# A change to a kernel

A Trainium2 kernel in raw Bass. Each change is traced through the code before it is run; then its result is given, and at the end why.

## The inputs

From the reference program:

~~~python
kernel_name = 'mk_flamingo_gated_d2_seqx_r8_606c4e'
~~~

The reference program's inputs, by name, type and shape:

~~~text
x: float32 [128, 64, 128]
ctx_1024: float32 [128, 64, 128]
mask_1x1xSxS2_ff0: float32 [1, 1, 64, 64]
mask_BxS2_bk1: bool [128, 64]
g_xattn: float32 [2]
g_ffn: float32 [2]
L0_xattn_Wq: float32 [128, 128]
L0_xattn_bq: float32 [128]
L0_xattn_Wk: float32 [128, 128]
L0_xattn_bk: float32 [128]
L0_xattn_Wv: float32 [128, 128]
L0_xattn_bv: float32 [128]
L0_xattn_Wo: float32 [128, 128]
L0_xattn_bo: float32 [128]
L0_ffn_router_w: float32 [8, 128]
L0_ffn_w_fc: float32 [8, 128, 512]
L0_ffn_b_fc: float32 [8, 512]
L0_ffn_w_proj: float32 [8, 512, 128]
L0_ffn_b_proj: float32 [8, 128]
L1_xattn_Wq: float32 [128, 128]
L1_xattn_bq: float32 [128]
L1_xattn_Wk: float32 [128, 128]
L1_xattn_bk: float32 [128]
L1_xattn_Wv: float32 [128, 128]
L1_xattn_bv: float32 [128]
L1_ffn_W1: float32 [512, 128]
L1_ffn_b1: float32 [512]
L1_ffn_W2: float32 [128, 512]
L1_ffn_b2: float32 [128]
~~~

## The kernel

This version passes the check below. Parts that the changes do not touch are left out, as marked.

~~~python
from contextlib import ExitStack
import concourse.bass as bass
from concourse import mybir
ALU = mybir.AluOpType
ACT = mybir.ActivationFunctionType
AX_X = mybir.AxisListType.X
F32 = mybir.dt.float32
F32R = mybir.dt.float32r
BF16 = mybir.dt.bfloat16
U8 = mybir.dt.uint8
U32 = mybir.dt.uint32
P = 128
BATCH, SEQ, DM = 128, 64, 128
NTOK = BATCH * SEQ
TILES = NTOK // P
QUAD = 4
SUPERS = TILES // QUAD
ST = QUAD * P
HEADS, DH = 16, 8
GROUPS = HEADS // 2
# ... lines 21 to 26 left out
EXPERTS = 8
REGION = NTOK + RT
ETILES = (2 * NTOK + EXPERTS * (RT - 1)) // RT
RW = DM + 4
SPARE = ETILES - 2 * NTOK // RT
PADDED = EXPERTS + SPARE
MAGIC = 12582912.0
HID = 512
CHUNKS = HID // P
CT = 2 * QUAD
NCH = TILES // CT
RING = 4
# ... lines 39 to 45 stand in the diff
    tokens_to, weights_to, ball, tables, ends = (g[n] for n in ("tokens_to", "weights_to", "ball", "tables", "ends"))
    wq, wk, wv, wo, bv, bo = (sb(f"a_{n}", [P, DM], F32) for n in ("wq", "wk", "wv", "wo", "bv", "bo"))
    bq, bk = (sb(f"a_{n}", [P, 1], F32) for n in ("bq", "bk"))
    mask = sb("a_mask", [P, SEQ], F32)
    ctx_in = sb("a_ctx_in", [P, CTX_RING, QUAD, DM], F32)
    diff1, var1, nmr = (sb(f"a_{n}", [P, TILES], F32) for n in ("diff1", "var1", "nmr"))
    xn = sb("a_xn", [P, 2, QUAD, DM], F32)
    xn_t = sb("a_xn_t", [P, ST], F32)
    ctx_t = sb("a_ctx_t", [P, ST], F32)
# ... lines 55 to 59 left out
    probs = sb("a_probs", [P, 4, HEADS, SEQ], F32)
    top = sb("a_top", [P, 4, HEADS], F32)
    probs_t = sb("a_probs_t", [P, 2, GROUPS, P], F32)
    rsum = sb("a_rsum", [P, HEADS], F32)
    heads = sb("a_heads", [P, HEADS, DH], F32)
    heads_t = sb("a_heads_t", [P, P], F32)
    gated = sb("a_gated", [P, QUAD, DM], F32)
    TE = [P, CT, EXPERTS]
    rw = sb("r_rw", [EXPERTS, DM], F32)
    rw_t = sb("r_rw_t", [P, EXPERTS], F32)
    bias_rows = sb("r_bias_rows", [EXPERTS * (CHUNKS + 1), P], F32)
# ... lines 71 to 73 left out
    mv = sb("r_mv", [P, TILES, 2], F32)
# ... lines 75 to 77 left out
    logits, work, order, earlier = (sb(f"r_{n}", TE, F32) for n in ("logits", "work", "order", "earlier"))
    hot = sb("r_hot", [P, 2, CT, EXPERTS], F32)
# ... lines 80 to 83 left out
    before, ones = (sb(f"r_{n}", [P, P], BF16) for n in ("before", "ones"))
    total, upto, resets = (sb(f"r_{n}", [P, EXPERTS, CT + 1], F32) for n in ("total", "upto", "resets"))
    base, count, ntile, tile_end, skip = (sb(f"r_{n}", [P, EXPERTS], F32)
# ... lines 87 to 90 left out
    wk1, wv1, bv1 = (sb(f"n_{n}", [P, DM], F32) for n in ("wk1", "wv1", "bv1"))
# ... lines 92 to 94 left out
    ps_s = ctx.enter_context(nc.psum_tensor("a_ps_s", [P, BANDS, 2, QUAD, SEQ], F32))
    ps_pt = [ctx.enter_context(nc.psum_tensor(f"a_ps_pt{j}", [P, 4, P], F32)) for j in range(2)]
    ps_1 = ctx.enter_context(nc.psum_tensor("a_ps_1", [P, QUAD, P], F32))
    ps_o = ctx.enter_context(nc.psum_tensor("a_ps_o", [P, 512], F32))
    x_in = [sem(f"x_in{n}") for n in range(len(X_LOADS))]
    raw_in = [sem(f"r_raw_in{u}") for u in range(2)]
    sent = [sem(f"r_sent{r}") for r in range(RING)]
    loaded = [sem(f"a_loaded{b}") for b in range(CTX_RING)]
    keys_out, values_out = ([sem(f"n_{n}_out{u}") for u in range(2)] for n in ("keys", "values"))
# ... lines 104 to 114 stand in the diff
     ids, ends_ready, table_step, tables_ready, padded) = (sem("r_" + n) for n in (
         "rw_in", "bias_in", "consts", "const_step", "resets_set", "mv_ready", "var2_ready", "rstd2_ready", "nmr2_ready", "row_ready",
         "x2t_ps", "x2t_sb", "l_ps", "l_sb", "small_ps", "small_sb", "hi_done", "lo_done", "weights_out", "first_pick",
         "second_pick", "ratio_ready", "cn_ps", "placed", "gate_set", "ids", "ends_ready", "table_step", "tables_ready",
         "padded"))
    (kv_in, k1_ps, k1_sb, v1_ps, v1_raw, v1_sb) = (sem("n_" + n) for n in (
        "kv_in", "k1_ps", "k1_sb", "v1_ps", "v1_raw", "v1_sb"))
    FIRST_OPS, SECOND_OPS, PLACE_OPS, GATE_OPS = 5, 8, 7, 4
    CONSTS = 10
# ... lines 124 to 132 stand in the diff
        return bank[:].rearrange("p a b -> p (a b)")
    def exps_of(t):
        return 2 * min(t + 1, TILES)
    def rows_sent(c):
        return 16 * 2 * CT * (c // RING + 1)
    def padding(eng, n, first):
        for columns, src in ((slice(0, DM), zeros[:].unsqueeze(1).broadcast_to([P, RT // P, DM])),
# ... lines 140 to 147 left out
    def _(sp):
        def load_x(n):
            first, end = X_LOADS[n]
            sp.dma_start(x_sb[:, first:end, :], x_view[:, first:end, :]).then_inc(x_in[n], 16)
        def load_ctx(n):
            if n >= CTX_RING:
                sp.wait_ge(ct_ps, n - CTX_RING + 1)
# ... lines 155 to 159 left out
        def store_values(v):
            sp.wait_ge(v1_sb, v + 1)
            sp.dma_start(g["values"][:, QUAD * v:QUAD * v + QUAD, :], values1[:, v % 2]).then_inc(values_out[v % 2], 16)
# ... lines 163 to 170 left out
        for n, name in enumerate(("g_xattn", "g_ffn")):
            sp.dma_start(tg[:, 2 * n:2 * n + 2], d[name].partition_broadcast(P)).then_inc(gates_in, 16)
        for dst, name in ((wv, "Wv"), (wo, "Wo")):
# ... lines 174 to 187 left out
        sp.dma_start(bias_rows[EXPERTS * CHUNKS:, :], d["L0_ffn_b_proj"]).then_inc(bias_in, 16)
# ... lines 189 to 226 left out
        sp.wait_ge(weights_out, 16 * EXPERTS)
# ... lines 228 to 231 left out
    def _(pool):
        pool.memset(ident[:], 0.0).then_inc(ident_step, 1)
        pool.wait_ge(ident_step, 1)
        pool.affine_select(out=ident[:], in_=ident[:], compare_op=ALU.not_equal, fill=1.0, base=0,
# ... lines 236 to 239 left out
        for u in range(2):
            for r in range(2):
                column = vals[u][SEQ * r:SEQ * r + SEQ].rearrange("p t b (g w) -> p (t b g) w", w=2 * VW)
# ... lines 243 to 247 left out
        pool.tensor_scalar(bo[:], bo[:], tg[:, 0:1], None, ALU.mult).then_inc(bo_set, 1)
        pool.wait_ge(bo_set, 1)
        def routing_consts(nth):
# ... lines 251 to 263 left out
            if nth == 2:
                pool.iota(order[:], pattern=[[0, CT], [-1, EXPERTS]], base=EXPERTS, channel_multiplier=0,
# ... lines 266 to 268 left out
                pool.iota(base[:], pattern=[[REGION, EXPERTS]], base=0, channel_multiplier=0,
                          allow_small_or_imprecise_dtypes=True).then_inc(consts, 1)
                pool.iota(total[:, :, 0], pattern=[[REGION, EXPERTS]], base=0, channel_multiplier=0,
# ... lines 272 to 275 left out
                    pool.iota(every[:, :, k, DM], pattern=[[2 * P, RING * CT]], base=k, channel_multiplier=2,
                              allow_small_or_imprecise_dtypes=True).then_inc(ids, 1)
                    pool.memset(every[:, :, k, DM + 2:RW], 0.0).then_inc(ids, 1)
        for s in STEPS:
# ... lines 280 to 285 stand in the diff
                    if m == 0:
                        pool.wait_ge(consts, 2)
                    pool.tensor_tensor(rstd2[:, four], mv[:, four, 1], power[:, 0], ALU.add).then_inc(var2_ready, 1)
                    pool.wait_ge(var2_ready, m + 1)
                    pool.tensor_tensor(rstd2[:, four], rstd2[:, four], power[:, 1], ALU.pow).then_inc(rstd2_ready, 1)
                if there(t - 4, TILES) and j % 2:
                    pool.wait_ge(y_sb, t - 3)
                    if j == 1:
# ... lines 294 to 303 stand in the diff
                if j == 0 and s % 2 == 0 and RING <= c < NCH:
                    pool.wait_ge(sent[c % RING], rows_sent(c - RING))
                    pool.tensor_scalar(rows[:, c % RING, :, :, DM], rows[:, c % RING, :, :, DM],
                                       2.0 * P * CT * RING, 1.0, ALU.add, ALU.mult).then_inc(ids, 1)
# ... lines 308 to 321 left out
    @block.scalar
    def _(act):
        def spread_keys(n, heads_of):
# ... lines 325 to 335 stand in the diff
        def copy_context(n):
            act.wait_ge(ct_ps, n + 1)
            act.activation(ctx_t[:], flat(ps_1), ACT.Copy).then_inc(ct_sb, 1)
        def copy_x(n):
            act.wait_ge(xt_ps, n + 1)
            act.activation(xn_t[:], flat(ps_pt[0]), ACT.Copy).then_inc(xt_sb, 1)
        def queries(n):
            if n >= 2:
                act.wait_ge(s_ps, n * 2 - 2)
            act.wait_ge(q_ps, n + 1)
            act.activation(q_t[:, n % 2], flat(ps_pt[0]), ACT.Identity, bias=bq[:, 0:1], scale=DH ** -0.5)\
                .then_inc(q_sb, 1)
        def std(tiles, nth):
            act.wait_ge(var_ready, nth + 1)
# ... lines 350 to 356 stand in the diff
        act.wait_ge(k_ps, 1)
        spread_keys(0, (0, 1))
        copy_x(0)
# ... lines 360 to 376 stand in the diff
            act.activation(keys1[:, v % 2], band(1), ACT.Identity, bias=bk1[:, 0:1]).then_inc(k1_sb, 1)
# ... lines 378 to 387 stand in the diff
            for h in range(2):
                act.wait_ge(pt_ps, t * 2 - 3 + h)
# ... lines 390 to 396 stand in the diff
            if m // 2 >= RING:
                act.wait_ge(sent[r], rows_sent(m // 2 - RING))
            for k in ks:
                t2 = QUAD * m + k
                act.activation(rows[:, r, QUAD * (m % 2) + k, :, 0:DM],
                               x_sb[:, t2].unsqueeze(1).broadcast_to([P, 2, DM]), ACT.Identity,
                               bias=nmr2[:, t2:t2 + 1], scale=rstd2[:, t2:t2 + 1]).then_inc(row_ready, 1)
        def copy_small():
            act.wait_ge(small_ps, 2)
            act.activation(rw_t[:], ps_pt[0][:, 0, 0:EXPERTS], ACT.Copy).then_inc(small_sb, 1)
            act.activation(ball[:, :, 0:CHUNKS], ps_pt[0][:, 1, 0:EXPERTS * CHUNKS]
                           .rearrange("p (e a) -> p e a", e=EXPERTS), ACT.Copy).then_inc(small_sb, 1)
            act.activation(ball[:, :, CHUNKS], ps_pt[0][:, 1, EXPERTS * CHUNKS:EXPERTS * (CHUNKS + 1)], ACT.Copy)\
                .then_inc(small_sb, 1)
        def copy_x2(m):
# ... lines 412 to 414 left out
            act.activation(x2_t[:], ps_pt[0][:], ACT.Copy).then_inc(x2t_sb, 1)
        def high_parts(e):
# ... lines 417 to 420 left out
            act.activation(hi, raw[:, e % 2], ACT.Copy).then_inc(hi_done, 1)
# ... lines 422 to 424 left out
                act.wait_ge(gate_set, GATE_OPS * c)
            act.activation(ratio[:], diff[:], ACT.Exp).then_inc(ratio_ready, 1)
        for s in STEPS:
# ... lines 428 to 470 stand in the diff
        for e in range(1, EXPERTS, 2):
            padding_of(act, e)
    @block.tensor
    def _(pe):
        def scores(j, u):
            for t in range(2):
                for i in range(BANDS):
                    for b in range(2):
                        at = slice(P * (j + t) + SEQ * b, P * (j + t) + SEQ * b + SEQ)
                        quarter = slice(32 * i, 32 * i + 32)
                        mm = pe.matmul(ps_s[SEQ * b:SEQ * b + SEQ, i, t], q_t[quarter, u, at], spread[quarter, u, :, at],
                                       start=True, stop=True)
            return mm
        def transpose_context(n):
# ... lines 485 to 487 left out
            for k in range(QUAD):
                mm = pe.transpose(ps_1[:, k], ctx_in[:, n % CTX_RING, k, :], ident[:])
            mm.then_inc(ct_ps, 1)
        def transpose_x(n):
            pe.wait_ge(xn_ready, QUAD * n + QUAD)
            for k in range(QUAD):
                mm = pe.transpose(ps_pt[0][:, k], xn[:, n % 2, k, :], ident[:])
            mm.then_inc(xt_ps, 1)
        def keys(n):
            pe.wait_ge(ct_sb, n + 1)
            pe.matmul(flat(ps_1), wk[:], ctx_t[:], start=True, stop=True).then_inc(k_ps, 1)
        def queries(n):
            pe.wait_ge(xt_sb, n + 1)
            pe.matmul(flat(ps_pt[0]), wq[:], xn_t[:], start=True, stop=True).then_inc(q_ps, 1)
        def values(n):
            pe.wait_ge(k_sb, n * 4 + 4)
# ... lines 504 to 524 stand in the diff
        pe.wait_ge(k_in, 32)
        keys(0)
        transpose_x(0)
        pe.wait_ge(q_in, 32)
        queries(0)
        pe.wait_ge(w_in, 16 * 6)
        values(0)
        def small_transposes(t):
            pe.wait_ge(rw_in, 16)
            pe.wait_ge(bias_in, 32)
            rows_of_bias = EXPERTS * (CHUNKS + 1)
            pe.transpose(ps_pt[0][:, 0, 0:EXPERTS], rw[:], ident[0:EXPERTS, 0:EXPERTS]).then_inc(small_ps, 1)
            pe.transpose(ps_pt[0][:, 1, 0:rows_of_bias], bias_rows[:],
                         ident[0:rows_of_bias, 0:rows_of_bias]).then_inc(small_ps, 1)
        def transpose_x2(m):
# ... lines 540 to 542 left out
            for k in range(QUAD):
                mm = pe.transpose(ps_pt[0][:, k], rows[:, m // 2 % RING, QUAD * (m % 2) + k, 0, 0:DM], ident[:])
            mm.then_inc(x2t_ps, 1)
        def router(m):
# ... lines 547 to 549 left out
            for k in range(QUAD):
                at = LOGITS_AT + 32 * (m % 2) + EXPERTS * k
                mm = pe.matmul(ps_o[:, at:at + EXPERTS], x2_t[:, k], rw_t[:], start=True, stop=True)
            mm.then_inc(l_ps, 1)
        def counts(c):
            pe.wait_ge(second_pick, SECOND_OPS * c + SECOND_OPS)
            for at, sums in ((0, before), (1, ones)):
                mm = pe.matmul(ps_o[:, COUNTS_AT + 64 * at:COUNTS_AT + 64 * at + 64], sums[:],
                               chosen[:].rearrange("p t e -> p (t e)"), start=True, stop=True)
            mm.then_inc(cn_ps, 1)
        for s in STEPS:
            n, u, m = s + 1, s % 2, s - 2
            for j in range(QUAD):
                t = s * QUAD + j
                if there(t, TILES) and j % 2 == 0:
                    if j == 0:
                        pe.wait_ge(q_sb, s + 1)
                        pe.wait_ge(k_sb, s * 4 + 4)
# ... lines 568 to 578 stand in the diff
                        pe.wait_ge(placed, PLACE_OPS * min((s - 7) // 2, NCH - 1) + 2)
                    if s % 2 and there(c, NCH):
                        pe.wait_ge(l_sb, min(s - 3, SUPERS))
                        counts(c)
                    if there(s - 3, SUPERS):
                        router(s - 3)
                if there(t - 3, TILES):
                    pe.wait_ge(v_sb, (t - 3) // QUAD * 4 + 4)
                    pe.wait_ge(pt_sb, t * 2 - 4)
                    for gr in range(GROUPS):
                        for b in range(2):
                            cols = slice(2 * VW * gr, 2 * VW * gr + 2 * VW)
# ... lines 591 to 596 stand in the diff
                    if t - 2 >= 1:
# ... lines 598 to 612 stand in the diff
                                              .rearrange("p j k -> p (j k)"), ident[:])
# ... lines 614 to 619 stand in the diff
                        pe.wait_ge(q_sb, 1)
# ... lines 621 to 648 stand in the diff
        def row_stats(n):
            first, end = X_LOADS[n]
            dve.wait_ge(x_in[n], 16)
            for t in range(first, end):
                dve.bn_stats(stats[:, t], x_sb[:, t]).then_inc(stats1, 1)
        def variances(tiles, nth):
            mu, df, var = mean[:, tiles], diff1[:, tiles], var1[:, tiles]
            two = stats[:, tiles]
            dve.wait_ge(stats1, tiles.stop)
            dve.tensor_tensor(mu, two[:, :, 1], two[:, :, 4], ALU.add).then_inc(step1, 1)
            dve.tensor_tensor(df, two[:, :, 1], two[:, :, 4], ALU.subtract).then_inc(step1, 1)
# ... lines 660 to 675 left out
        def wide(x):
            return x.unsqueeze(2).broadcast_to(TE)
# ... lines 678 to 691 left out
        def second_choice(c):
# ... lines 693 to 702 left out
            dve.tensor_tensor(diff[:], best[:, 1], best[:, 0], ALU.subtract).then_inc(second_pick, 1)
# ... lines 704 to 734 left out
        def gates(c):
# ... lines 736 to 746 left out
            dve.tensor_scalar(rows[:, r, :, 0, DM + 1], inv[:], tg[:, 2:3], None, ALU.mult).then_inc(gate_set, 1)
# ... lines 748 to 761 left out
        def values(s):
            if s == 0:
                dve.wait_ge(ones_set, 4)
                dve.wait_ge(w_in, 16 * 6)
            dve.wait_ge(v_ps, s + 1)
            if s >= 2:
                dve.wait_ge(o_ps, (s - 1) * QUAD)
            for b in range(2):
                for r in range(2):
                    src = ps_1[SEQ * b:SEQ * b + SEQ].rearrange("p t (g r e) -> p t g r e", r=2, e=DH)
                    bias = bv[SEQ * b:SEQ * b + SEQ].rearrange("p (g r e) -> p g r e", r=2, e=DH)
                    out = vals[s % 2][SEQ * r:SEQ * r + SEQ, :, b].rearrange("p t (g w) -> p t g w", w=2 * VW)
                    dve.tensor_tensor(out[:, :, :, VW * r:VW * r + DH], src[:, :, :, r],
                                      bias[:, :, r].unsqueeze(1).broadcast_to([SEQ, QUAD, GROUPS, DH]),
                                      ALU.add).then_inc(v_sb, 1)
        def take_logits(m):
# ... lines 778 to 780 left out
            dve.tensor_copy(logits[:, QUAD * (m % 2):QUAD * (m % 2) + QUAD].rearrange("p t e -> p (t e)"),
                            ps_o[:, LOGITS_AT + 32 * (m % 2):LOGITS_AT + 32 * (m % 2) + 32]).then_inc(l_sb, 1)
        def row_offsets(m):
            four = slice(QUAD * m, QUAD * m + QUAD)
            dve.wait_ge(rstd2_ready, m + 1)
            dve.scalar_tensor_tensor(out=nmr2[:, four], in0=mv[:, four, 0], scalar=-1.0, in1=rstd2[:, four],
                                     op0=ALU.mult, op1=ALU.mult).then_inc(nmr2_ready, 1)
        def add_bias(n):
# ... lines 789 to 791 left out
            xs = x_sb[:, QUAD * n:QUAD * n + QUAD, :]
            dve.tensor_tensor(xs, xs, bo[:].unsqueeze(1).broadcast_to([P, QUAD, DM]), ALU.add).then_inc(bo_added, 1)
        def low_parts(e):
            dve.wait_ge(hi_done, e + 1)
            own_parts = parts[:, e % 2].rearrange("p (k w) n -> p k w n", w=2)
            dve.tensor_tensor(own_parts[:, :, 1], raw[:, e % 2], own_parts[:, :, 0].bitcast(F32), ALU.subtract)\
                .then_inc(lo_done, 1)
        for s in STEPS:
            for j in range(QUAD):
# ... lines 801 to 815 stand in the diff
                        dve.wait_ge(pt_ps, t * 2 - 6)
                    dve.tensor_tensor(probs[:, j].rearrange("p (i k) q -> p i k q", i=BANDS), ps_s[:, :, j % 2],
                                      mask[:].unsqueeze(1).unsqueeze(1).broadcast_to([P, BANDS, QUAD, SEQ]),
                                      ALU.subtract).then_inc(s_sb, 1)
                if there(t - 3, TILES):
                    dve.wait_ge(o_ps, t - 2)
                    if t - 3 >= 1:
                        dve.wait_ge(ot_ps, t - 3)
                    o = ps_o[:, 0:VB].rearrange("p (h w) -> p h w", w=VW)
                    dve.reciprocal(rsum[:], o[:, :, DH]).then_inc(rsum_ready, 1)
# ... lines 826 to 828 left out
                if j == 1 and s % 2 and there(c, NCH):
                    take_counts(c)
                if there(t - 3, TILES):
# ... lines 832 to 839 stand in the diff
                    if j == 2:
                        gates(c)
                c = (s - 4) // 2
                if s % 2 == 0 and there(c, NCH):
                    if j == 1:
# ... lines 845 to 850 stand in the diff
                    add_bias(s + 1)
                if j == 3 and s % 2 and there(s // 2, EXPERTS):
                    low_parts(s // 2)
                if there(t, TILES):
                    dve.wait_ge(s_sb, t + 1)
                    dve.tensor_reduce(top[:, j], probs[:, j], AX_X, ALU.max).then_inc(top_ready, 1)
# ... lines 857 to 865 left out
                if v is not None:
                    if v == 0:
                        dve.wait_ge(kv_in, 64)
                    dve.wait_ge(v1_ps, v + 1)
                    if v >= 2:
                        dve.wait_ge(values_out[v % 2], 16 * (v // 2))
                    dve.tensor_tensor(values1[:, v % 2],
                                      band(2 + v % 2).rearrange("p (k c) -> p k c", c=DM),
                                      bv1[:].unsqueeze(1).broadcast_to([P, QUAD, DM]), ALU.add).then_inc(v1_raw, 1)
# ... lines 875 to 882 left out
        then(dve.tensor_tensor(count[:], total[:, :, 0], base[:], ALU.subtract))
        then(dve.tensor_scalar(ntile[:], count[:], 1.0 / RT, (RT - 1.0) / RT - 0.5 + 0.5 / RT, ALU.mult, ALU.add))
        then(dve.tensor_scalar(ntile[:], ntile[:], MAGIC, MAGIC, ALU.add, ALU.subtract))
# ... lines 886 to 890 left out
        for e in range(EXPERTS):
# ... lines 892 to 906 left out
def there(n, count):
    return not isinstance(n, int) or 0 <= n < count
# ... lines 909 to 915 left out
def layer1_attention(nc, ctx, d, g, sb, sem):
    x_sb, ident, tg = g["x_sb"], g["ident"], g["tanh_gates"]
# ... lines 918 to 931 left out
    mv = sb("c_mv", [P, TILES, 2], F32)
    std = sb("c_std", [P, TILES], F32)
    xn = sb("c_xn", [P, 2, QUAD, DM], F32)
    xn_t = sb("c_xn_t", [P, ST], F32)
    q = sb("c_q", [P, ST], F32)
    ntop = sb("c_ntop", [P, 2, QUAD], F32)
    probs = sb("c_probs", [P, 2, QUAD, P], F32)
# ... lines 939 to 941 left out
    def bank(name):
        return ctx.enter_context(nc.psum_tensor(name, [P, QUAD, P], F32))
    ps_x, ps_q, ps_pt, ps_w = (bank(f"c_ps_{n}") for n in ("x", "q", "pt", "w"))
    ps_s, ps_o = ([bank(f"c_ps_{n}{u}") for u in range(2)] for n in "so")
    two_in = [sem(f"c_two_in{n}") for n in range(len(TWO_LOADS))]
    k_in, m_in, v_in = ([sem(f"c_{n}_in{u}") for u in range(2)] for n in "kmv")
# ... lines 948 to 952 left out
    (w_in, q_in, mask_cast, consts, terms, wpeak_ready, wrows_ps, wboth_ready, wpeaks_ps,
# ... lines 954 to 956 left out
     pt_ps, pt_sb, o_ps, gain_ready, x_out, stats_out, warmed) = (sem("c_" + n) for n in names)
# ... lines 958 to 966 left out
    def _(sp):
# ... lines 968 to 976 left out
        def load_values(n):
            sp.dma_start(vals[:, n % 2], g["values"][:, n * QUAD:n * QUAD + QUAD, :]).then_inc(v_in[n % 2], 16)
# ... lines 979 to 997 left out
        for n in range(2, SUPERS + 1):
# ... lines 999 to 1002 left out
            if n > 2:
                sp.wait_ge(o_ps, n - 2)
                load_values(n - 1)
    @block.gpsimd
    def _(pool):
# ... lines 1008 to 1018 left out
        pool.memset(term_q[32:33, 0:SEQ], 1.0).then_inc(terms, 1)
        pool.memset(term_q[64:65, SEQ:P], 1.0).then_inc(terms, 1)
        def add_results(n):
# ... lines 1022 to 1024 left out
            pool.tensor_tensor(x_sb[:, tiles(n)], x_sb[:, tiles(n)], two[:, n, :, 0], ALU.add).then_inc(pool_added, 1)
        def normalise(n):
            pool.wait_ge(rstd_ready, batch_of[n] + 1)
            if n >= 2:
                pool.wait_ge(xt_ps, n - 1)
            pool.tensor_tensor(xn[:, n % 2], x_sb[:, tiles(n)], mv[:, tiles(n), 0:1].broadcast_to([P, QUAD, DM]),
                               ALU.subtract).then_inc(x_less, 1)
            pool.wait_ge(x_less, n + 1)
            pool.tensor_tensor(xn[:, n % 2], xn[:, n % 2], rstd[:, tiles(n)].unsqueeze(2).broadcast_to([P, QUAD, DM]),
                               ALU.mult).then_inc(xn_ready, 1)
# ... lines 1035 to 1045 left out
    def _(act):
        act.activation(warm[:], tg[:, 0:1], ACT.Square).then_inc(warmed, 1)
# ... lines 1048 to 1050 left out
        def roots(n):
            of = slice(BATCHES[n][0] * QUAD, BATCHES[n][1] * QUAD)
            act.wait_ge(mv_ready, BATCHES[n][1] * QUAD)
            act.activation(std[:, of], mv[:, of, 1], ACT.Sqrt, bias=eps[:, 0:1]).then_inc(std_ready, 1)
        def evict_x(n):
# ... lines 1056 to 1058 left out
            act.activation(xn_t[:], ps_x[:].rearrange("p a b -> p (a b)"), ACT.Copy).then_inc(xt_sb, 1)
        def evict_q(n):
# ... lines 1061 to 1063 left out
            act.activation(q[:], ps_q[:].rearrange("p a b -> p (a b)"), ACT.Identity, bias=bq[:, 0:1]).then_inc(q_sb, 1)
# ... lines 1065 to 1071 left out
        for n in range(2):
            act.activation(w[:, n], w[:, n], ACT.Identity, scale=winv[:, n:n + 1], bias=magic[:, 0:1]).then_inc(w_rounded, 1)
        evict_x(1)
        for s in range(SUPERS + 1):
            u = s % 2
            if s >= 1:
                act.wait_ge(pt_ps, s)
                if s >= 2:
                    act.wait_ge(o_ps, s - 1)
                act.activation(probs_t[:], ps_pt[:], ACT.Identity, scale=tg[:, 1:2]).then_inc(pt_sb, 1)
            if s + 1 < SUPERS:
                evict_q(s + 1)
            if s < SUPERS:
                act.wait_ge(top_ready, s + 1)
# ... lines 1086 to 1092 left out
            if s == 1:
                for n in range(2):
                    act.wait_ge(wt_ps, n + 1)
                    act.activation(wqt[:, n], ps_w[:], ACT.Identity, bias=magic[:, 1:2]).then_inc(wt_sb, 1)
# ... lines 1097 to 1100 left out
    def _(pe):
        def transpose_x(n):
# ... lines 1103 to 1105 left out
            for k in range(QUAD):
                mm = pe.transpose(ps_x[:, k], xn[:, n % 2, k], ident[:])
            mm.then_inc(xt_ps, 1)
        def queries(n):
            pe.wait_ge(xt_sb, n + 1)
            if n >= 1:
                pe.wait_ge(q_sb, n)
            pe.matmul(ps_q[:].rearrange("p a b -> p (a b)"), wq[:], xn_t[:], start=True, stop=True).then_inc(q_ps, 1)
        def scores(n):
# ... lines 1115 to 1120 left out
            for k in range(QUAD):
                tok = slice(P * k, P * k + P)
                pe.matmul(ps_s[u][:, k], q[:, tok], keys_t[:, u, tok], start=True, stop=False)
                mm = pe.matmul(ps_s[u][:, k], term_q[:], term_k[:, u, k].rearrange("p b k -> p (b k)"),
                               start=False, stop=True)
            mm.then_inc(s_ps, 1)
        pe.wait_ge(wpeak_ready, 2)
        pe.transpose(ps_w[0:2, 0, :], wpeak[:], ident[:]).then_inc(wrows_ps, 1)
        pe.wait_ge(wboth_ready, 1)
        pe.transpose(ps_w[:, 1, 0:2], wboth[:].broadcast_to([2, P]), ident[0:2, 0:2]).then_inc(wpeaks_ps, 1)
# ... lines 1131 to 1136 left out
        for s in range(SUPERS + 1):
            u = s % 2
            if s >= 1:
# ... lines 1140 to 1142 left out
                for k in range(QUAD):
                    mm = pe.transpose(ps_pt[:, k], probs[:, 1 - u, k], ident[:])
# ... lines 1145 to 1147 left out
            if s >= 1:
# ... lines 1149 to 1152 left out
                for k in range(QUAD):
                    mm = pe.matmul(ps_o[1 - u][:, k], probs_t[:, k], vals[:, 1 - u, k], start=True, stop=True)
# ... lines 1155 to 1159 left out
            if s == 1:
                for n in range(2):
# ... lines 1162 to 1164 left out
                    for c in range(CHUNKS):
                        mm = pe.transpose(ps_w[:, c], w[:, n, c], ident[:])
# ... lines 1167 to 1250 left out
def layer1_ffn(nc, ctx, d, g, sb, sem):
    x_sb, ident, tg = g["x_sb"], g["ident"], g["tanh_gates"]
    mean, rstd = g["mean"], g["rstd"]
    ROOMS = 4
# ... lines 1255 to 1261 left out
    both = sb("d_both", [2, 1], F32)
# ... lines 1263 to 1275 left out
        def then(ins, wait=True):
# ... lines 1277 to 1291 left out
    def bank(name):
        return ctx.enter_context(nc.psum_tensor(name, [P, CHUNKS, P], F32))
# ... lines 1294 to 1304 left out
     h_scale, x_less, b2_added, t_ready, c_ready, hq_ready, y_ps, x_out, stored, warmed) = (sem("d_" + n) for n in names)
# ... lines 1306 to 1321 left out
    def _(pool):
        def normalise(n):
            if n >= ROOMS:
                pool.wait_ge(xt_ps, n - ROOMS + 1)
            four = slice(n * QUAD, n * QUAD + QUAD)
            room = xq32[:, n % ROOMS]
            pool.tensor_tensor(room, x_sb[:, four, :], mean[:, four].unsqueeze(2).broadcast_to([P, QUAD, DM]),
                               ALU.subtract).then_inc(x_less, 1)
            pool.wait_ge(x_less, n + 1)
            pool.tensor_tensor(room, room, rstd[:, four].unsqueeze(2).broadcast_to([P, QUAD, DM]),
                               ALU.mult).then_inc(n_ready, 1)
# ... lines 1333 to 1389 left out
    def _(pe):
# ... lines 1391 to 1395 left out
        def transpose_x(n):
# ... lines 1397 to 1399 left out
            for k in range(QUAD):
                mm = pe.transpose(ps_x[:, k], xq32[:, n % ROOMS, k], ident[:])
# ... lines 1402 to 1415 left out
        for s in range(SUPERS):
# ... lines 1417 to 1419 left out
            for k in range(QUAD):
                for c in range(CHUNKS):
                    mm = pe.matmul(ps_y[s % 2][:, k], hq[:, s % 2, c, P * k:P * k + P], wqt[:, 1, c],
# ... lines 1423 to 1487 left out
def experts(nc, ctx, d, g, sb, sem):
    ident = g["ident"]
# ... lines 1490 to 1492 left out
    ROWS, SETS = 6, 3
# ... lines 1494 to 1502 left out
    ps_x = ctx.enter_context(nc.psum_tensor("e_ps_x", [P, NR, P], F32))
    ps_h = [ctx.enter_context(nc.psum_tensor(f"e_ps_h{n}", [P, RT], F32)) for n in range(CHUNKS)]
    ps_y = [ctx.enter_context(nc.psum_tensor(f"e_ps_y{n}", [P, RT], F32)) for n in range(2)]
    ps_r = ctx.enter_context(nc.psum_tensor("e_ps_r", [P, NR, P], F32))
    names = ("xt_ps", "xt_hi", "xt_lo", "h_ps", "h_sb", "h_hi", "h_lo", "h_used", "yt_sb", "yr_ps", "to_ready", "y_sb")
    (xt_ps, xt_hi, xt_lo, h_ps, h_sb, h_hi, h_lo, h_used, yt_sb, yr_ps, to_ready, y_sb) = (sem("e_" + n) for n in names)
# ... lines 1509 to 1511 left out
    with nc.Block() as block:
# ... lines 1513 to 1548 left out
        def _(act):
            for t in range(-2, ETILES + 1):
# ... lines 1551 to 1573 left out
                if there(last, ETILES):
# ... lines 1575 to 1577 left out
                    for r in range(NR):
                        act.activation(y[:, last % 2, r], ps_r[:, r], ACT.Copy,
                                       scale=rows_in[:, last % ROWS, r, DM + 1:DM + 2]).then_inc(y_sb, 1)
# ... lines 1581 to 1584 left out
        def _(pe):
            for t in range(-2, ETILES + 1):
# ... lines 1587 to 1608 left out
                for c in range(CHUNKS):
# ... lines 1610 to 1613 left out
                    if c == 0:
                        if there(m, ETILES):
# ... lines 1616 to 1618 left out
                            for r in range(NR):
                                mm = pe.transpose(ps_x[:, r], rows_in[:, m % ROWS, r, 0:DM], ident[:])
                            mm.then_inc(xt_ps, 1)
                        if there(last, ETILES):
# ... lines 1623 to 1625 left out
                            for r in range(NR):
                                mm = pe.transpose(ps_r[:, r], yt[:, P * r:P * r + P], ident[:])
# ... lines 1628 to 1656 left out
def scales_on_dve(dve, g, room, nth, tiles):
    stats, mean, rstd = (g[n][:, tiles] for n in ("stats", "mean", "rstd"))
# ... lines 1659 to 1681 left out
def flamingo(nc, d, stages=None):
    with ExitStack() as whole:
        g = {
            "x_sb": whole.enter_context(nc.sbuf_tensor("x_sb", [P, TILES, DM], F32)),
            "stats": whole.enter_context(nc.sbuf_tensor("stats", [P, TILES, 6], F32)),
            "mean": whole.enter_context(nc.sbuf_tensor("mean", [P, TILES], F32)),
            "rstd": whole.enter_context(nc.sbuf_tensor("rstd", [P, TILES], F32)),
            "ext": whole.enter_context(nc.sbuf_tensor("ext", [P, 2, TILES], F32)),
            "wscale": whole.enter_context(nc.sbuf_tensor("wscale", [P, 2], F32)),
            "ident": whole.enter_context(nc.sbuf_tensor("ident", [P, P], F32)),
            "tanh_gates": whole.enter_context(nc.sbuf_tensor("tanh_gates", [P, 4], F32)),
            "ball": whole.enter_context(nc.sbuf_tensor("ball", [P, EXPERTS, CHUNKS + 1], F32)),
            "tables": whole.enter_context(nc.sbuf_tensor("tables", [1, 2, ETILES], U32)),
            "ends": whole.enter_context(nc.sbuf_tensor("ends", [1, EXPERTS], U32)),
# ... lines 1696 to 1700 left out
        for group in stages or STAGES:
            with ExitStack() as shared:
                def sb(name, shape, dt):
                    return shared.enter_context(nc.sbuf_tensor(name, shape, dt))
                def sem(name):
                    group_sems.append(nc.alloc_semaphore(name=name))
                    return group_sems[-1]
# ... lines 1708 to 1733 left out
~~~

## The check

Each version is built for the chip and then run in the instruction-level simulator with its race detector on. The run must end, and the outputs must be finite and agree with the reference within bounds. A version can fail by a data race, a semaphore race, a deadlock, NaN or inf, wrong values, a read of memory that it has not written, or a refusal by the build. The simulator fills memory that was never written with NaN and refuses most reads of bytes that still belong to an earlier tile.

## Change 1, to the kernel above

~~~diff
--- before.py
+++ after.py
@@ -39,7 +39,7 @@
 CTX_RING = 4
 FIRST = 3 * QUAD
 X_LOADS = [(t, t + QUAD) for t in range(0, FIRST, QUAD)] + [(t, t + 13) for t in range(FIRST, TILES, 13)]
-LOGITS_AT, COUNTS_AT = 256, 320
+TURN_AT, LOGITS_AT, COUNTS_AT = 144, 272, 336
 def layer0(nc, ctx, d, g, sb, sem):
     x_sb, stats, ident, tg = g["x_sb"], g["stats"], g["ident"], g["tanh_gates"]
     mean, rstd = g["mean"], g["rstd"]
@@ -104,11 +104,11 @@
     (gates_in, q_in, k_in, w_in, ident_step, gates_ready, bq_set, own_set, stats1, step1, var_ready, std_ready,
      rstd_ready, nmr_ready, vals_set, ones_set, mask_set, bo_set, xn_ready, bo_added, xt_ps, ct_ps, xt_sb, ct_sb, q_ps,
      k_ps, q_sb, k_sb, v_ps, v_sb, s_ps, s_sb, top_ready, shifted, pt_ps, pt_sb, o_ps, rsum_ready, o_sb, ot_ps, ot_sb,
-     y_ps, y_sb, x_out, stats2) = (sem("a_" + n) for n in (
+     y_sb, x_out, stats2) = (sem("a_" + n) for n in (
          "gates_in", "q_in", "k_in", "w_in", "ident_step", "gates_ready", "bq_set", "own_set", "stats1", "step1",
          "var_ready", "std_ready", "rstd_ready", "nmr_ready", "vals_set", "ones_set", "mask_set", "bo_set", "xn_ready",
          "bo_added", "xt_ps", "ct_ps", "xt_sb", "ct_sb", "q_ps", "k_ps", "q_sb", "k_sb", "v_ps", "v_sb", "s_ps", "s_sb",
-         "top_ready", "shifted", "pt_ps", "pt_sb", "o_ps", "rsum_ready", "o_sb", "ot_ps", "ot_sb", "y_ps", "y_sb",
+         "top_ready", "shifted", "pt_ps", "pt_sb", "o_ps", "rsum_ready", "o_sb", "ot_ps", "ot_sb", "y_sb",
          "x_out", "stats2"))
     (rw_in, bias_in, consts, const_step, resets_set, mv_ready, var2_ready, rstd2_ready, nmr2_ready, row_ready, x2t_ps, x2t_sb, l_ps,
      l_sb, small_ps, small_sb, hi_done, lo_done, weights_out, first_pick, second_pick, ratio_ready, cn_ps, placed, gate_set,
@@ -124,9 +124,12 @@
     ctx_view = d["ctx_1024"].rearrange("(a b) s c -> (b s) a c", b=2)
     x_view = d["x"].rearrange("(a b) s c -> (b s) a c", b=2)
     STEPS = range(0, SUPERS + 6)
+    NEXT_SLOTS = (65, 66, 67, 69, 70, 71, 74, 75, 76, 78, 79, 80, 81, 82, 83, 84)
     SCATTER_LAG = 23
     def next_of(t):
-        return t - TILES - 1 if TILES < t <= TILES + SUPERS else None
+        return NEXT_SLOTS.index(t) if t in NEXT_SLOTS else None
+    context1 = (ctx_t, xn_t)
+    turn = ps_o[:, TURN_AT:TURN_AT + P]
     def band(i):
         return ps_s[:, i].rearrange("p t k q -> p (t k q)")
     def flat(bank):
@@ -280,6 +283,10 @@
             for j in range(QUAD):
                 t = s * QUAD + j
                 m = s - 2
+                if there(t, TILES):
+                    pool.wait_ge(top_ready, t + 1)
+                    pool.tensor_tensor(probs[:, j], probs[:, j], top[:, j].unsqueeze(2).broadcast_to([P, HEADS, SEQ]),
+                                       ALU.subtract).then_inc(shifted, 1)
                 if there(m, SUPERS) and j == 0:
                     four = slice(QUAD * m, QUAD * m + QUAD)
                     pool.wait_ge(mv_ready, QUAD * m + QUAD)
@@ -294,10 +301,6 @@
                         pool.wait_ge(bo_added, s)
                     xs = x_sb[:, t - 5:t - 3, :]
                     pool.tensor_tensor(xs, xs, gated[:, j - 1:j + 1], ALU.add).then_inc(x_out, 1)
-                if there(t, TILES):
-                    pool.wait_ge(top_ready, t + 1)
-                    pool.tensor_tensor(probs[:, j], probs[:, j], top[:, j].unsqueeze(2).broadcast_to([P, HEADS, SEQ]),
-                                       ALU.subtract).then_inc(shifted, 1)
                 if s == 1:
                     routing_consts(j)
                 c = s // 2 - 1
@@ -325,11 +328,11 @@
             for k in heads_of:
                 act.activation(spread[:, n % 2, k], flat(ps_1), ACT.Identity,
                                bias=own_bk[:, k:k + 1], scale=own[:, k:k + 1]).then_inc(k_sb, 1)
-        def normalise(n):
+        def normalise(n, ks):
             act.wait_ge(nmr_ready, 1 if n < FIRST // QUAD else 2)
             if n >= 2:
                 act.wait_ge(xt_ps, n - 1)
-            for k in range(QUAD):
+            for k in ks:
                 t = QUAD * n + k
                 act.activation(xn[:, n % 2, k], x_sb[:, t], ACT.Identity, bias=nmr[:, t:t + 1], scale=rstd[:, t:t + 1])\
                     .then_inc(xn_ready, 1)
@@ -350,7 +353,7 @@
             act.activation(var1[:, tiles], var1[:, tiles], ACT.Sqrt).then_inc(std_ready, 1)
         std(slice(0, FIRST), 0)
         copy_context(0)
-        normalise(0)
+        normalise(0, range(QUAD))
         act.wait_ge(q_in, 32)
         act.activation(bq[:], bq[:], ACT.Copy, scale=DH ** -0.5).then_inc(bq_set, 1)
         act.wait_ge(own_set, 2)
@@ -360,17 +363,21 @@
         spread_keys(0, (2, 3))
         act.wait_ge(bq_set, 1)
         queries(0)
-        normalise(1)
+        normalise(1, range(QUAD))
         act.wait_ge(gates_in, 32)
         act.activation(tg[:], tg[:], ACT.Tanh).then_inc(gates_ready, 1)
         act.wait_ge(gates_ready, 1)
         def tanh_values(v):
             act.wait_ge(v1_raw, v + 1)
             act.activation(values1[:, v % 2], values1[:, v % 2], ACT.Tanh).then_inc(v1_sb, 1)
+        def next_context(v):
+            act.wait_ge(ct_ps, SUPERS + v + 1)
+            if v >= 2:
+                act.wait_ge(v1_ps, v - 1)
+            else:
+                act.wait_ge(v_ps, SUPERS)
+            act.activation(context1[v % 2][:], band(0), ACT.Copy).then_inc(ct_sb, 1)
         def next_keys(v):
-            act.wait_ge(ct_ps, SUPERS + v + 1)
-            act.wait_ge(v1_ps, v) if v else act.wait_ge(v_ps, SUPERS)
-            act.activation(ctx_t[:], band(0), ACT.Copy).then_inc(ct_sb, 1)
             act.wait_ge(k1_ps, v + 1)
             if v >= 2:
                 act.wait_ge(keys_out[v % 2], 16 * (v // 2))
@@ -378,10 +385,10 @@
             if v:
                 tanh_values(v - 1)
         def gate(t, j):
-            act.wait_ge(y_ps, t - 3)
+            act.wait_ge(o_ps, t - 2)
             if t - 4 >= 4:
                 act.wait_ge(x_out, t // 2 - 3)
-            act.activation(gated[:, j], ps_pt[1][:, 1, :], ACT.Identity, scale=tg[:, 0:1]).then_inc(y_sb, 1)
+            act.activation(gated[:, j], turn, ACT.Identity, scale=tg[:, 0:1]).then_inc(y_sb, 1)
         def exponentials(t, j):
             if t - 2 >= 2:
                 act.wait_ge(o_ps, t - 3)
@@ -390,7 +397,7 @@
                 act.activation(probs_t[:, j % 2, 4 * h:4 * h + 4, :], ps_pt[h][:], ACT.Exp).then_inc(pt_sb, 1)
         def copy_heads(t):
             act.wait_ge(ot_ps, t - 2)
-            act.activation(heads_t[:], ps_pt[1][:, 0, :], ACT.Copy).then_inc(ot_sb, 1)
+            act.activation(heads_t[:], turn, ACT.Copy).then_inc(ot_sb, 1)
         def token_rows(m, ks):
             act.wait_ge(nmr2_ready, m + 1)
             r = m // 2 % RING
@@ -428,43 +435,46 @@
             n, m = s + 1, s - 2
             for j in range(QUAD):
                 t = s * QUAD + j
-                if j == 0 and there(s + 2, SUPERS):
-                    normalise(s + 2)
-                if j == 2 and there(n, SUPERS):
-                    act.wait_ge(k_ps, n + 1)
-                    spread_keys(n, (0, 1))
-                if j == 3 and there(n, SUPERS):
-                    spread_keys(n, (2, 3))
                 if there(t - 4, TILES):
                     gate(t, j)
                 if there(t - 2, TILES):
                     exponentials(t, j)
                 if j == 0 and there(n, SUPERS):
-                    copy_x(n)
                     copy_context(n)
-                if j == 1 and there(n, SUPERS):
-                    queries(n)
                 if there(t - 3, TILES):
                     copy_heads(t)
+                if j == 0 and there(n, SUPERS):
+                    copy_x(n)
                 if j == 0 and s == 0:
                     std(slice(FIRST, TILES), 1)
-                if j == 1 and s % 2 and there(s // 2, EXPERTS):
+                if j == 0 and s % 2 and there(s // 2, EXPERTS):
                     high_parts(s // 2)
-                if j == 2 and s == 1:
+                if j == 0 and there(s + 2, SUPERS):
+                    normalise(s + 2, (0, 1))
+                if j == 1 and s == 1:
                     copy_small()
-                if j == 1 and there(m, SUPERS):
-                    token_rows(m, (0, 1))
+                if j == 1 and there(n, SUPERS):
+                    act.wait_ge(k_ps, n + 1)
+                    spread_keys(n, range(QUAD))
+                if j == 2 and there(n, SUPERS):
+                    queries(n)
                 if j == 2 and there(m, SUPERS):
-                    token_rows(m, (2, 3))
+                    token_rows(m, range(QUAD))
                 if j == 3 and there(m, SUPERS):
                     copy_x2(m)
                 c = (s - 4) // 2
                 if j == 3 and s % 2 == 0 and there(c, NCH):
                     second_weights(c)
+                if j == 3 and there(s + 2, SUPERS):
+                    normalise(s + 2, (2, 3))
+                if t == TILES:
+                    next_context(0)
                 v = next_of(t)
                 if v is not None:
                     if v == 0:
                         act.wait_ge(kv_in, 64)
+                    if v + 1 < SUPERS:
+                        next_context(v + 1)
                     next_keys(v)
         tanh_values(SUPERS - 1)
         act.wait_ge(ends_ready, 1)
@@ -504,21 +514,23 @@
             for k in range(QUAD):
                 mm = pe.matmul(ps_1[:, k], ctx_t[:, P * k:P * k + P], wv[:], start=True, stop=True)
             mm.then_inc(v_ps, 1)
-        def next_keys_values(v):
+        def next_context(v):
             n = SUPERS + v
             pe.wait_ge(loaded[n % CTX_RING], 16 * (n // CTX_RING) + 16)
             pe.wait_ge(ct_sb, n) if v else pe.wait_ge(s_sb, TILES)
             for k in range(QUAD):
                 mm = pe.transpose(band(0)[:, P * k:P * k + P], ctx_in[:, n % CTX_RING, k, :], ident[:])
             mm.then_inc(ct_ps, 1)
-            pe.wait_ge(ct_sb, n + 1)
+        def next_keys_values(v):
+            pe.wait_ge(ct_sb, SUPERS + v + 1)
             if v:
                 pe.wait_ge(k1_sb, v)
-            pe.matmul(band(1), wk1[:], ctx_t[:], start=True, stop=True).then_inc(k1_ps, 1)
+            pe.matmul(band(1), wk1[:], context1[v % 2][:], start=True, stop=True).then_inc(k1_ps, 1)
             if v >= 2:
                 pe.wait_ge(v1_raw, v - 1)
             for k in range(QUAD):
-                mm = pe.matmul(band(2 + v % 2)[:, P * k:P * k + P], ctx_t[:, P * k:P * k + P], wv1[:], start=True, stop=True)
+                mm = pe.matmul(band(2 + v % 2)[:, P * k:P * k + P], context1[v % 2][:, P * k:P * k + P], wv1[:],
+                               start=True, stop=True)
             mm.then_inc(v1_ps, 1)
         pe.wait_ge(ident_step, 2)
         transpose_context(0)
@@ -568,11 +580,11 @@
                     if t >= 2:
                         pe.wait_ge(s_sb, t)
                     scores(j, u).then_inc(s_ps, 1)
-                if there(t - 4, TILES):
-                    pe.wait_ge(ot_sb, t - 3)
-                    pe.matmul(ps_pt[1][:, 1, :], heads_t[:], wo[:], start=True, stop=True).then_inc(y_ps, 1)
                 if t - 4 >= 0:
                     pe.wait_ge(o_sb, min(t - 3, TILES))
+                    pe.wait_ge(ot_sb, min(t - 3, TILES))
+                if t - 5 >= 0:
+                    pe.wait_ge(y_sb, min(t - 4, TILES))
                 if j == 1:
                     c = (s - 5) // 2
                     if s >= 7:
@@ -591,6 +603,9 @@
                             mm = pe.matmul(ps_o[SEQ * b:SEQ * b + SEQ, cols],
                                            probs_t[:, (j + 1) % 2, gr, SEQ * b:SEQ * b + SEQ],
                                            vals[(t - 3) // QUAD % 2][:, (j + 1) % 4, b, cols], start=True, stop=True)
+                if there(t - 4, TILES):
+                    mm = pe.matmul(turn, heads_t[:], wo[:], start=True, stop=True)
+                if there(t - 3, TILES + 1):
                     mm.then_inc(o_ps, 1)
                 if there(t - 2, TILES):
                     pe.wait_ge(shifted, t - 1)
@@ -598,15 +613,13 @@
                         pe.wait_ge(pt_sb, t * 2 - 4)
                     if j == 1 and there(n, SUPERS):
                         pe.wait_ge(xt_sb, n + 1)
-                    if j == 2 and there(n, SUPERS):
+                    if j == 2 and s == 1:
+                        pe.wait_ge(small_sb, 3)
+                    if j == 3 and there(n, SUPERS):
                         pe.wait_ge(q_sb, n + 1)
-                    if j == 3 and s == 1:
-                        pe.wait_ge(small_sb, 3)
                     if j == 0 and there(s - 3, SUPERS):
                         pe.wait_ge(x2t_sb, s - 2)
                     for h in range(2):
-                        if h == 1 and there(t - 4, TILES):
-                            pe.wait_ge(y_sb, t - 3)
                         for k in range(4):
                             mm = pe.transpose(ps_pt[h][:, k, :],
                                               probs[:, (j + 2) % 4, 8 * h + 2 * k:8 * h + 2 * k + 2]
@@ -614,6 +627,12 @@
                         mm.then_inc(pt_ps, 1)
                 if j == 0 and there(n, SUPERS):
                     transpose_context(n)
+                if there(t - 3, TILES):
+                    if there(t - 4, TILES):
+                        pe.wait_ge(y_sb, t - 3)
+                    pe.wait_ge(o_sb, t - 2)
+                    pe.transpose(turn, heads[:].rearrange("p h e -> p (h e)"), ident[:]).then_inc(ot_ps, 1)
+                if j == 0 and there(n, SUPERS):
                     if t - 2 >= 0:
                         pe.wait_ge(pt_sb, t * 2 - 3)
                     else:
@@ -621,28 +640,25 @@
                     transpose_x(n)
                 if j == 1 and there(n, SUPERS):
                     keys(n)
-                    if t - 2 >= 0:
-                        pe.wait_ge(pt_sb, t * 2 - 3)
-                    queries(n)
-                if j == 2 and s == 1:
+                if j == 1 and s == 1:
                     pe.wait_ge(pt_sb, t * 2 - 3)
                     small_transposes(t)
+                if j == 2 and there(n, SUPERS):
+                    pe.wait_ge(pt_sb, t * 2 - 3)
+                    queries(n)
                 if j == 3 and there(n, SUPERS):
                     values(n)
                 if j == 3 and there(m, SUPERS):
                     pe.wait_ge(pt_sb, exps_of(t - 2) - 1)
                     transpose_x2(m)
-                if there(t - 3, TILES):
-                    pe.wait_ge(pt_sb, exps_of(t - 2))
-                    if there(t - 4, TILES):
-                        pe.wait_ge(y_sb, t - 3)
-                    pe.wait_ge(o_sb, t - 2)
-                    pe.transpose(ps_pt[1][:, 0, :], heads[:].rearrange("p h e -> p (h e)"), ident[:])\
-                        .then_inc(ot_ps, 1)
+                if t == TILES:
+                    next_context(0)
                 v = next_of(t)
                 if v is not None:
                     if v == 0:
                         pe.wait_ge(kv_in, 64)
+                    if v + 1 < SUPERS:
+                        next_context(v + 1)
                     next_keys_values(v)
     @block.vector
     def _(dve):
@@ -801,15 +817,7 @@
                 t = s * QUAD + j
                 if j == 0 and there(s, SUPERS):
                     values(s)
-                if there(t - 5, TILES) and j % 2 == 0:
-                    dve.wait_ge(x_out, t // 2 - 2)
-                    for k in range(2):
-                        dve.bn_stats(stats[:, t - 6 + k], x_sb[:, t - 6 + k]).then_inc(stats2, 1)
                 m = s - 2
-                if j == 0 and there(m, SUPERS):
-                    dve.wait_ge(stats2, QUAD * m + QUAD)
-                    for k in range(QUAD):
-                        dve.bn_aggr(mv[:, QUAD * m + k], stats[:, QUAD * m + k]).then_inc(mv_ready, 1)
                 if there(t, TILES):
                     dve.wait_ge(s_ps, s * 2 + j // 2 + 1)
                     if t >= 4:
@@ -832,8 +840,14 @@
                     dve.wait_ge(rsum_ready, t - 2)
                     dve.tensor_tensor(heads[:], o[:, :, 0:DH], rsum[:].unsqueeze(2).broadcast_to([P, HEADS, DH]),
                                       ALU.mult).then_inc(o_sb, 1)
-                if j == 1 and there(m, SUPERS):
-                    row_offsets(m)
+                if there(t - 5, TILES) and j % 2 == 0:
+                    dve.wait_ge(x_out, t // 2 - 2)
+                    for k in range(2):
+                        dve.bn_stats(stats[:, t - 6 + k], x_sb[:, t - 6 + k]).then_inc(stats2, 1)
+                if j == 0 and there(m, SUPERS):
+                    dve.wait_ge(stats2, QUAD * m + QUAD)
+                    for k in range(QUAD):
+                        dve.bn_aggr(mv[:, QUAD * m + k], stats[:, QUAD * m + k]).then_inc(mv_ready, 1)
                 if s % 2 and there(c, NCH):
                     if j == 1:
                         places(c)
@@ -845,6 +859,8 @@
                         first_choice(c)
                     if j == 2:
                         second_choice(c)
+                if j == 1 and there(m, SUPERS):
+                    row_offsets(m)
                 if j == 2 and s == 0:
                     add_bias(0)
                 if j == 3 and there(s + 1, SUPERS):
~~~

### Trace

1. Hunks in order.
- `TURN_AT, LOGITS_AT, COUNTS_AT` become 144, 272, 336 in `ps_o`.
- `y_ps` goes.
- `NEXT_SLOTS`, `context1 = (ctx_t, xn_t)` and `turn` (128 columns of `ps_o`) are new.
- Pool subtracts `top` first in each slot.
- `normalise` takes `ks`.
- ACT splits off `next_context`. `gate` and `copy_heads` read `turn`, and the slot order changes (`copy_context` before `copy_x`, `queries` at j 2).
- PE splits off `next_context`. The output projection goes to `turn` under `o_ps`, the head transpose goes to `turn`, and small transposes and `queries` move one slot.
- DVE moves `bn_stats`, `bn_aggr` and `row_offsets` later.

2. Columns of `ps_o`. The head results have 16 heads. With DH 8 plus the sum at index DH, the indexing is consistent with a width of 9, giving VB 144, though the line defining it is left out. `turn` is 144..271, logits 272..335, counts 336..463. All lie within 512 columns, one 2 KiB bank, with no overlap.

3. Count of `o_ps`. At t=3 only the value matmuls run, giving 1. At t=4 `mm = pe.matmul(turn, heads_t[:], wo[:], ...)` is last and the count is 2. At t=67, `there(64, 65)` holds and the count is 65. `gate` waits `t - 2`: 2 at t=4 and 65 at t=67. DVE waits `t - 2`, 1 to 64. `exponentials` waits `t - 3`, which still covers the read of `probs_t` by the matmuls of slot t-1. `values(s)` waits `(s - 1) * QUAD`, meaning tiles through 4s-5, unchanged.

4. Can PE write `ps_o` while it is being read? At slot t, PE first waits `o_sb` t-3, `ot_sb` t-3 and `y_sb` t-4. These are the DVE read, `copy_heads` and `gate` of slot t-1. At t=4 they are 1, 1 and none. At t=30 they are 27, 27, 26. At t=68 they clamp to 64. The head transpose then waits `y_sb, t - 3` (the gate of this slot) and `o_sb, t - 2`. PE writes into the bank are therefore ordered after those reads. `take_counts` stands before the `o_sb` instruction; the call of `take_logits` is left out.

5. ACT against DVE on `ps_o`. After `o_ps` reaches t-2, ACT reads `turn` and DVE reads `o` and the denominators. Nothing orders the two reads. They touch disjoint columns and neither writes, so no data hazard in the memory sense exists. The Trainium skill's PSUM page states that ScalarE and VectorE reads of one bank and quadrant collide on silicon, reads against reads included. Whether the checker reports two reads is not shown. This stays open as a risk.

6. Cycle check of the slot. PE issues value matmuls and projection. ACT's `gate` gives `y_sb`. PE's probability transposes need `shifted` t-1 from an earlier slot. ACT's exponentials follow, and then `copy_context` needs only `transpose_context`, which PE issues before waiting `y_sb` and `o_sb`. `copy_heads` follows the head transpose, and `copy_x` follows `transpose_x`. Both queues have the same order. At j 1, `keys` precedes the small transposes on PE, while ACT takes `copy_small` first. PE does not wait for key copies between them, so both proceed.

7. `ps_pt[0]` in the steady state. At s=1: t=4 `transpose_x`; t=5 probabilities after `xt_sb` 3, then the small transposes; t=6 after `small_sb` 3, then `queries`; t=7 after `q_sb` 3. `transpose_x2` starts at s=2 j 3 and the next slot waits `x2t_sb`. Each user waits `pt_sb` 2t-3 first, the half-0 exponential. `ps_pt[1]` now holds only probabilities, guarded by `pt_sb` 2t-4.

8. The first trip differs. At t=0 PE transposes x(1) into `ps_pt[0]`. At t=1 `there(t - 2, TILES)` is false, so the `xt_sb` wait is skipped, and `queries(1)`, which formerly waited `xt_sb` 2 there, is now at t=2 after the probability transposes. What orders `copy_x(1)` before the transposes at t=2? `keys(1)` waits `ct_sb` 2, but ACT now issues `copy_context` before `copy_x`, so that count does not cover it. The `shifted` 1 wait covers only tile 0 on Pool.

9. One further route exists. ACT issues `std(slice(FIRST, TILES), 1)` after `copy_x(1)`, and DVE's scale calculation consumes the root. PE at t=2 waits `s_sb` 2, DVE's mask instruction of slot 1. If DVE consumes `std_ready` 2 in slot 0, the chain is `copy_x`, the root, DVE, `s_sb` 2, PE. ACT is strict FIFO in the PSUM page's words. The DVE call of `variances` for the later tiles is left out. Because ACT stands at this root before its t=2 exponentials, its input must be produced before DVE's slot-3 `o_ps` wait, and a slot-0 position matches ACT's. This is plausible but not printed.

10. Normalisation. `normalise(s + 2, (0, 1))` at j 0 and `(2, 3)` at j 3 finish at 4(s+2)+4 before `transpose_x(s + 2)` in the next super step. The buffer wait `xt_ps, n - 1` remains. `add_bias(s + 1)` needs values finished one step earlier. `q_t` is guarded by `s_ps`, 2n-2. `spread` is guarded by `k_ps`, issued on PE after the old scores.

11. DVE and Pool reorder. At t=8, DVE waits `x_out` 2, which Pool gives at t=7, whose shift uses `top_ready` 8 from DVE slot 7. `stats2` is then 4, equal to 4m+4 for m=0. Pool's `rstd2` follows, `row_offsets` runs at j 1, the token rows at j 2 and `transpose_x2` at j 3. No cycle.

12. Layer-1 context. `NEXT_SLOTS` has 16 entries, 65 to 84, within t up to 87. At 64, context 0 is written to `ctx_t` after `v_ps` 16. At 65, context 1 goes to `xn_t`; its last reader, `queries(15)`, precedes `values(15)` on PE, so `v_ps` 16 closes it. At 66, context 2 reuses `ctx_t` after `v1_ps` 1. For v=15, context 15 waits `v1_ps` 14. PE's `next_context(v + 1)` waits `ct_sb` SUPERS+v+1 before overwriting band 0, and band 1 waits `k1_sb` v. SP's order of loads and stores is left out.

13. Weighing. No count, capacity or cycle fails in the printed lines. The riskiest new access is the t=2 probability transpose over x(1) in `ps_pt[0]`; it is closed only if DVE takes the second root in slot 0, carried by `s_sb` 2. The unordered ACT and DVE reads of `ps_o` rank second. Both would be data races. A narrow pass is the forecast.

Verdict before the run: it passes the check (chance of passing: 52 in 100).

### Result

The version failed with a data race.

~~~text
PsumBankConflict: PSUM bank conflict (core 0): PE WRITE(a_ps_pt0) and the earlier Activation READ(a_ps_pt0) both use PSUM bank 4, partitions 0-31, and nothing orders them: the earlier instruction is Activation instruction #20 and engine PE is only synchronized with Activation instructions through #19.
Prior Instruction I-1118 : ACT Activation wait:S[a_xt_ps]>=2 out=[dt.float32@a_xn_t_set:[[512, 128], [1, 512]]] in=[dt.float32@a_ps_pt0_set:[[512, 128], [1, 512]], 0, 1, 0] func=ActivationFunctionType.Copy  update:S[a_xt_sb]++1
Current Instruction I-2505 :  PE Matmult wait:S[a_shifted]>=1 out=[dt.float32@a_ps_pt0_set:[[512, 128], [1, 128]]] in=[dt.float32@ident_set:[[128, 128], [1, 128]], dt.float32@a_probs_set:[[4096, 128], [1, 128]]] start_tensor_calc=True stop_tensor_calc=True is_transpose=True tile_size=(128, 128) tile_position=(0, 0) 
~~~

## Trying a fix

Step 8 found this fault: I-1118 is `copy_x(1)`, raising `a_xt_sb` to 2; I-2505 is the t=2 transpose in `ps_pt[0]`, waiting only `a_shifted` 1. PE knows Activation through #19, not #20. The skipped `xt_sb` wait must also stand at t=2; later super steps keep theirs.

~~~diff
--- before.py
+++ after.py
@@ -612,5 +612,5 @@
                     if t - 2 >= 1:
                         pe.wait_ge(pt_sb, t * 2 - 4)
-                    if j == 1 and there(n, SUPERS):
+                    if (j == 1 or t == 2) and there(n, SUPERS):
                         pe.wait_ge(xt_sb, n + 1)
                     if j == 2 and s == 1:
~~~

At t=2 `n + 1` is 2, so PE waits for `copy_x(1)` before it writes `ps_pt[0]`. ACT issues that copy in slot 0 and needs only `transpose_x(1)`, which PE issued in slot 0, so no cycle arises. The count is reached once and stays. The open risk is step 5: the ACT read of `turn` and the DVE read of the head results in one bank of `ps_o` stay unordered, and the checker may count two reads. Chance of passing: 66 in 100.

The patched version failed with a data race.

~~~text
PsumBankConflict: PSUM bank conflict (core 0): DVE READ(a_ps_o) and the earlier Activation READ(a_ps_o) both use PSUM bank 7, partitions 0-31, and nothing orders them: the earlier instruction is Activation instruction #36 and engine DVE is only synchronized with Activation instructions through #33. Two engines may not access one 2048-byte PSUM bank within the same 32-partition quadrant at the same time, reads included and whether or not their bytes overlap (here partitions 0-127 on Activation and 0-127 on DVE): the bank is one single-ported RAM per partition and the hardware does not arbitrate. On trn2 the NEFF runs to completion and NRT reports TRAINIUM_NC_ERROR_TYPE_PSUM_COLLISION (NRT_EXEC_COMPLETED_WITH_ERR, code 1004), a colliding read can return corrupted data and a colliding Activation or DVE write is mostly dropped; measured for every pairing of a PE write, an Activation read or write and a DVE read or write in one block, clean across quadrants and across banks. Order the two with a semaphore wait, or put them on different banks. (neuron-cc's scheduler fences such pairs, in a
~~~

### A second try, on top of the first

The first fault is gone; another that it hid now shows, the one step 5 left open. Activation #36 read `a_ps_o`, DVE then reads it, and DVE is synchronized with Activation only through #33; the printed message is cut. Moving `turn` into `ps_o` set it off. `gate` and the `reciprocal` both wait only `o_ps` t-2, so the reads are unordered in bank 7, though their columns differ. `copy_heads` waits `ot_ps`, which follows `o_sb`, so it comes after the slot's DVE reads. A repair must put `gate` before those reads. Waiting `y_sb` t-3 in DVE does so; Activation's queue then also places `copy_heads` of slot t-1 before them. The logits copy, likely between `reciprocal` and `o_sb`, and `take_counts` follow the same wait. Past t=66 PE's `y_sb` wait precedes the routing results.

~~~diff
--- before.py
+++ after.py
@@ -830,4 +830,5 @@
                     if t - 3 >= 1:
                         dve.wait_ge(ot_ps, t - 3)
+                        dve.wait_ge(y_sb, t - 3)
                     o = ps_o[:, 0:VB].rearrange("p (h w) -> p h w", w=VW)
                     dve.reciprocal(rsum[:], o[:, :, DH]).then_inc(rsum_ready, 1)
~~~

`gate` at t=4 raises `y_sb` to 1 and at t=66 to 63, exactly what DVE waits there; t=3 has no gate and no wait. `gate` needs `o_ps` of its slot and an older `x_out`, and the ACT work before it needs DVE results of earlier slots, so no cycle shows in the printed lines. Left over are a wait in a left-out line that closes one, a `take_logits` call placed elsewhere, and a later fault still hidden. Chance of passing: 77 in 100.

The patched version passed the check.

The run confirms the two patches together; nothing ran on a chip. The added wait cures the second fault: it orders real reads and leaves the change in place. `gate` and the `reciprocal` did not wait only for `o_ps`: the `reciprocal` also waits `ot_ps` t-3 from t=4, and `gate` waits `x_out` from t=8. Neither wait orders the two reads of one slot. The second try also said that a repair must put `gate` first, which is too strong: the opposite order, `gate` after those reads, would order this pair too. The place of the logits copy was a guess at left-out lines, which the pass does not prove.

## Why change 1 failed

What decides the first fault is a rule that the message and the PSUM page both state: a TensorE write and a ScalarE read of one bank and quadrant need an order. Before change 1, `queries(1)` waited `xt_sb` 2 in slot 1, and `copy_x` stood before `copy_context`, so `ct_sb` 2 covered the copy as well. A chip would be exposed too: the PSUM page reports wrong reads on collision, and an early write replaces x before it is copied (not run).

The second fault falls under the same rule, which holds for two reads and for disjoint columns. Before the change, `gate` and `copy_heads` read `ps_pt[1]` while DVE read the head results in `ps_o`, so the two engines read different banks. With `turn` in `ps_o`, sharing the wait on `o_ps` gives both engines a start and no order between them.

The trace in hindsight. Step 8 found the exact pair of the first fault, and step 9 went wrong. It let `std(slice(FIRST, TILES), 1)` carry the order through DVE to `s_sb` 2, calling this "plausible but not printed". Its argument only showed that the root's input must be produced early. It named DVE's scale calculation as the consumer, but did not show that DVE takes `std_ready` 2 in slot 0. The first message refutes the route.

The printed code did not show the route. `normalise` waits `nmr_ready` 2 only from n=3, first issued at s=1, so that use does not need the second root consumed in slot 0. Step 13 then ranked this access riskiest and made its closure conditional, yet forecast a pass.

Step 5 was right that ACT's `gate` and the DVE read of `ps_o` were unordered, and it left open whether the checker reports two reads. The run of the first try shows that it does. With the wait for `y_sb` the patched version has no such gap.

To carry over. When a consumer's wait moves to a later slot, or two copies swap order on the producing engine, check that some chain of waits still orders each read before another engine's write to the same PSUM bank and quadrant. Check the first trips too, where guards such as `there(t - 2, TILES)` are false. When a result moves into a bank that another engine reads, order the two engines' reads as well wherever they share a quadrant, in either order, even if their columns differ.
